# A change to a kernel

A Trainium2 kernel in Tile for eight cores. Each change is traced through the code before it is run; then its result is given, and at the end why.

## The inputs

From the reference program:

~~~python
kernel_name = 'mk_xattn_ffn_d1_seqx_r4_7472c3'
~~~

The reference program's inputs, by name, type and shape, before any split over the cores:

~~~text
x: bfloat16 [64, 128, 512]
ctx_2048: bfloat16 [64, 128, 512]
L0_xattn_Wq: bfloat16 [512, 2048]
L0_xattn_Wk: bfloat16 [512, 512]
L0_xattn_Wv: bfloat16 [512, 512]
L0_xattn_Wo: bfloat16 [2048, 512]
L0_xattn_q_norm_w: bfloat16 [128]
L0_xattn_k_norm_w: bfloat16 [128]
L0_ffn_gate_w: bfloat16 [12, 512]
L0_ffn_w1: bfloat16 [12, 64, 512]
L0_ffn_w2: bfloat16 [12, 512, 64]
L0_ffn_w3: bfloat16 [12, 64, 512]
~~~

## The kernel

This version passes the check below.

~~~python
import concourse.bass as bass
import concourse.tile as tile
from concourse import mybir
from concourse.libnrt import PhysicalAddress, get_dma_mask_from_physical, logical_to_physical_core_id
BF = mybir.dt.bfloat16
F32 = mybir.dt.float32
HF = mybir.dt.float16
U32 = mybir.dt.uint32
ACT = mybir.ActivationFunctionType
ALU = mybir.AluOpType
AX = mybir.AxisListType
P = 128
NB = 8
H = 16
G = 4
D = 512
KT_N = 4
E = 12
F = 64
NF = 6
CAP = 854
LAG = -1.0
DMA_B = 6
DMA_X = 4
GROUPS = [list(range(8))]
POOL = mybir.EngineType.Pool
SP = mybir.EngineType.SP
def input_shard_spec():
    dp = (("core_a", "core_b", "hbm"), None, None)
    return {"x": dp, "ctx_2048": dp}
def kernel(tc, ins, outs):
    nc = tc.nc
    out = outs[0]
    x_d, c_d = ins["x"], ins["ctx_2048"]
    wq_d, wk_d, wv_d, wo_d = (ins["L0_xattn_" + n] for n in ("Wq", "Wk", "Wv", "Wo"))
    gw_d = ins["L0_ffn_gate_w"]
    w1_d, w2_d, w3_d = (ins["L0_ffn_w%d" % i] for i in (1, 2, 3))
    pid = nc.vector.partition_id()
    from contextlib import ExitStack
    with ExitStack() as es:
        def pool(name, bufs=1, **k):
            return es.enter_context(tc.tile_pool(name=name, bufs=bufs, **k))
        cst = pool("cst")
        wp = pool("wp")
        big = pool("big")
        tmp = pool("tmp", bufs=2)
        ps = pool("ps", bufs=2, space=bass.MemoryType.PSUM)
        ident = cst.tile([P, P], BF, name="ident")
        identh = cst.tile([P, P], HF, name="identh")
        ones = cst.tile([P, P], BF, name="ones")
        tri = cst.tile([P, P], BF, name="tri")
        nc.vector.memset(ones[:], 1.0)
        nc.gpsimd.affine_select(identh[:], ones[:], pattern=[[-1, P]], compare_op=ALU.is_equal,
                                fill=0.0, base=0, channel_multiplier=1)
        nc.gpsimd.affine_select(ident[:], ones[:], pattern=[[-1, P]], compare_op=ALU.is_equal,
                                fill=0.0, base=0, channel_multiplier=1)
        nc.gpsimd.affine_select(tri[:], ones[:], pattern=[[1, P]], compare_op=ALU.is_gt,
                                fill=0.0, base=0, channel_multiplier=-1)
        esel = cst.tile([P, NF, 2, F], BF, name="esel")
        onesw = cst.tile([P, NF, 2, F], BF, name="onesw")
        nc.vector.memset(onesw[:], 1.0)
        nc.gpsimd.affine_select(esel[:], onesw[:], pattern=[[-2, NF], [-1, 2], [0, F]],
                                compare_op=ALU.is_equal, fill=0.0, base=0, channel_multiplier=1)
        iota12 = cst.tile([P, E], F32, name="iota12")
        nc.gpsimd.iota(iota12[:], pattern=[[1, E]], base=0, channel_multiplier=0,
                       allow_small_or_imprecise_dtypes=True)
        onesh = cst.tile([8, P], HF, name="onesh")
        nc.vector.memset(onesh[:], 1.0)
        eps6 = cst.tile([P, 1], F32, name="eps6")
        nc.vector.memset(eps6[:], 1e-6)
        eps5 = cst.tile([P, 1], F32, name="eps5")
        nc.vector.memset(eps5[:], 1e-5)
        blob = wp.tile([P, 28672], BF, name="blob", tag="blob")
        wo = blob[:, 0:8192].rearrange("p (h n) -> p h n", h=H)
        kT = blob[:, 8192:12288].bitcast(HF).rearrange("p (b g d) -> p b g d", b=NB, g=G)
        vv = blob[:, 12288:16384].bitcast(HF).rearrange("p (b n) -> p b n", b=NB)
        wk = blob[:, 16384:18432].rearrange("p (k n) -> p k n", k=KT_N)
        wv = blob[:, 18432:20480].rearrange("p (k n) -> p k n", k=KT_N)
        q1 = blob[:, 20480:28672].bitcast(HF).rearrange("p (h t) -> p h t", h=H)
        q0 = wp.tile([P, H, 512], HF, name="q0", tag="q0")
        qTs = [q0[:], q1]
        stg = wp.tile([P, 6144], BF, name="stg", tag="stg")
        cT = stg[:, 0:4096].rearrange("p (k t) -> p k t", k=KT_N)
        xT1 = wp.tile([P, KT_N, 512], HF, name="xT1")
        xTs = [stg[:, 4096:6144].bitcast(HF).rearrange("p (k t) -> p k t", k=KT_N), xT1[:]]
        wq = wp.tile([P, KT_N, H * P], BF, name="wq", tag="wq")
        xb = big.tile([P, NB, D], BF, name="xb")
        def ld_wq(eng, j):
            eng.dma_start(wq[:, :, j * 512:(j + 1) * 512],
                          wq_d[:, j * 512:(j + 1) * 512].rearrange("(k p) n -> p k n", p=P))
        def ld3(eng, dst, src, lo, n):
            eng.dma_start(dst[:, lo:lo + n, :], src[lo:lo + n].rearrange("b s d -> s b d"))
        def ld_cT(b, n):
            nc.sync.dma_start(cT[:, :, b * P:(b + n) * P], c_d[b:b + n].rearrange("b s d -> (b s) d"), transpose=True)
        nc.sync.dma_start(xb[:, 0, :], x_d[0])
        qw = cst.tile([P, 2], BF, name="qw")
        ld3(nc.scalar, xb, x_d, 1, 3)
        nc.scalar.preload_act_table_set("natural_log_exp_and_others")
        ld_cT(0, 2)
        nc.sync.dma_start(wk, wk_d[:, :].rearrange("(k p) n -> p k n", p=P))
        ld_wq(nc.sync, 0)
        nc.scalar.dma_start(qw[:, 0:1], ins["L0_xattn_q_norm_w"][:].rearrange("(p o) -> p o", o=1))
        nc.scalar.dma_start(qw[:, 1:2], ins["L0_xattn_k_norm_w"][:].rearrange("(p o) -> p o", o=1))
        nc.sync.dma_start(wv, wv_d[:, :].rearrange("(k p) n -> p k n", p=P))
        ld_cT(2, 2)
        ld_wq(nc.sync, 1)
        ld_cT(4, 4)
        ld_wq(nc.sync, 2)
        ld3(nc.sync, xb, x_d, 4, 4)
        ld_wq(nc.sync, 3)
        gwn = cst.tile([E, D], BF, name="gwn")
        nc.sync.dma_start(gwn[:], gw_d[:, :])
        wqk = cst.tile([P, 1], F32, name="wqk")
        r2 = tmp.tile([P, KT_N, E * F], BF, name="wraw2", tag="wraw", bufs=2)
        w2T = big.tile([P, NF, D], BF, name="w2T")
        w1T = tmp.tile([P, KT_N, NF * P], BF, name="w1T", tag="wraw", bufs=2)
        def load_late(b):
            if b in (2, 3, 4, 5):
                h = (b - 2) * 4
                nc.vector.tensor_copy(wo[:, h, 0:1], kT[:, b, 0, 0:1])
                nc.sync.dma_start(wo[:, h:h + 4, :], wo_d[h * P:(h + 4) * P, :].rearrange("(h p) n -> p h n", p=P))
            if b in (6, 7):
                k0 = (b - 6) * 2
                nc.vector.tensor_copy(r2[:, k0:k0 + 2, 0:1], kT[:, b, 0:2, 0:1])
                for k in range(k0, k0 + 2):
                    nc.sync.dma_start(r2[:, k, :].rearrange("p (e f) -> p e f", e=E),
                                      w2_d[:, k * P:(k + 1) * P, :].rearrange("e p f -> p e f"))
                for k in range(k0, k0 + 2):
                    nc.sync.dma_start(w2T[:, :, k * P:(k + 1) * P], r2[:, k, :], transpose=True)
            if b == 5:
                nc.vector.tensor_copy(w1T[:, :, 0:NF * P:192], kT[:, b, :, 0:4])
                load_T(w1_d, w1T)
        def load_T(wd, dst):
            rows = wd[:, :, :].rearrange("e f h -> (e f) h")
            for c in range(0, NF * P, 192):
                nc.sync.dma_start(dst[:, :, c:c + 192], rows[c:c + 192, :], transpose=True)
        def mm_ps(name):
            return ps.tile([P, 512], F32, name=name, tag="mm", bufs=3)
        def tr_ps(name, dt=HF):
            return ps.tile([P, 4, P], dt, name=name, tag="tr", bufs=2)
        def rsqrt(dst, src, scale, eps):
            n = src.shape[-1]
            t = tmp.tile([P, 16], F32, name="rs", tag="rs", bufs=4)
            nc.scalar.activation(t[:, :n], src, ACT.Ln, bias=eps[:], scale=scale)
            nc.scalar.activation(dst, t[:, :n], ACT.Exp, scale=-0.5)
        def layernorm(dst, src):
            st = tmp.tile([P, 6], F32, name="st", tag="st")
            mv = tmp.tile([P, 2], F32, name="mv", tag="mv")
            nc.vector.bn_stats(st[:], src)
            nc.vector.bn_aggr(mv[:], st[:])
            rstd = tmp.tile([P, 1], F32, name="rstd", tag="rstd")
            rsqrt(rstd[:], mv[:, 1:2], 1.0, eps5)
            nc.vector.tensor_scalar(dst, src, mv[:, 0:1], rstd[:, 0:1], ALU.subtract, ALU.mult)
        def kv(b):
            kp = mm_ps("ps_kv_kp") if b > 1 else ps.tile([P, 512], F32, name="kp", tag="sc", bufs=2)
            for k in range(KT_N):
                nc.tensor.matmul(kp[:], cT[:, k, b * P:(b + 1) * P], wk[:, k, :], start=k == 0, stop=k == KT_N - 1)
            yield 1.0
            ssk = tmp.tile([P, G], F32, name="ssk", tag="ssk")
            junk = tmp.tile([P, P], BF, name="junk", tag="junk")
            for g in range(G):
                nc.scalar.activation(junk[:], kp[:, g * P:(g + 1) * P], ACT.Square, accum_out=ssk[:, g:g + 1])
            rk = tmp.tile([P, G], F32, name="rk", tag="rk")
            rsqrt(rk[:], ssk[:], 1.0 / P, eps6)
            yield 0.0
            vp = mm_ps("ps_kv_vp")
            for k in range(KT_N):
                nc.tensor.matmul(vp[:], cT[:, k, b * P:(b + 1) * P], wv[:, k, :], start=k == 0, stop=k == KT_N - 1)
            (nc.scalar.copy if b > 1 else nc.vector.tensor_copy)(vv[:, b, :], vp[:])
            kn = tmp.tile([P, G, P], HF, name="kn", tag="kn")
            nc.vector.tensor_tensor(kn[:], kp[:].rearrange("p (g d) -> p g d", g=G),
                                    rk[:, :].unsqueeze(2).broadcast_to([P, G, P]), ALU.mult)
            yield 1.0
            yield LAG
            kT_p = tr_ps("ps_kv_kT_p")
            for g in range(G):
                nc.tensor.transpose(kT_p[:, g, :], kn[:, g, :], identh[:])
            nc.vector.tensor_scalar(kT[:, b, :, :], kT_p[:], wqk[:, 0:1], None, ALU.mult)
            load_late(b)
            yield 0.3
        def xnorm(hf):
            xT = xTs[hf]
            st = tmp.tile([P, 4, 6], F32, name="xst", tag="xst")
            mv = tmp.tile([P, 4, 2], F32, name="xmv", tag="xmv")
            rstd = tmp.tile([P, 4], F32, name="xrstd", tag="xrstd")
            xns = [None] * 4
            def apply(j):
                xns[j] = tmp.tile([P, D], HF, name="xn", tag="xn")
                nc.vector.tensor_scalar(xns[j][:], xb[:, hf * 4 + j, :], mv[:, j, 0:1], rstd[:, j:j + 1],
                                        ALU.subtract, ALU.mult)
                if hf:
                    nc.sync.dma_start(xT[:, :, j * P:(j + 1) * P], xns[j][:], transpose=True)
                    return None
                xp = tr_ps("ps_xnorm_xp")
                for k in range(KT_N):
                    nc.tensor.transpose(xp[:, k, :], xns[j][:, k * P:(k + 1) * P], identh[:])
                return xp
            def evac(j, xp):
                if not hf:
                    (nc.scalar.copy if j < 2 else nc.vector.tensor_copy)(xT[:, :, j * P:(j + 1) * P], xp[:])
            xp = [None] * 4
            for j in range(6):
                if j < 4:
                    stats = nc.vector.bn_stats(st[:, j, :], xb[:, hf * 4 + j, :])
                    if hf:
                        tc.keep_in_program_order(stats)
                    nc.vector.bn_aggr(mv[:, j, :], st[:, j, :])
                    rsqrt(rstd[:, j:j + 1], mv[:, j, 1:2], 1.0, eps5)
                if 0 < j < 5:
                    xp[j - 1] = apply(j - 1)
                if j > 1:
                    evac(j - 2, xp[j - 2])
                yield 0.25
                yield LAG
        rqs = [big.tile([P, 4, H], F32, name="rq%d" % i) for i in range(2)]
        def qgroup(hf, g):
            while "x%d" % hf not in fl.done:
                yield LAG
            q, xT = qTs[hf], xTs[hf]
            sqs = []
            for i in range(4):
                h = 4 * g + i
                qp = mm_ps("ps_qgroup_qp")
                for k in range(KT_N):
                    nc.tensor.matmul(qp[:], wq[:, k, h * P:(h + 1) * P], xT[:, k, :], start=k == 0, stop=k == KT_N - 1)
                if i % 2 and hf == 0 or i == 1:
                    nc.vector.tensor_copy(q[:, h, :], qp[:])
                else:
                    nc.scalar.copy(q[:, h, :], qp[:])
                sq = tmp.tile([P, 512], BF, name="sq", tag="sq", bufs=6)
                nc.gpsimd.tensor_tensor(sq[:], q[:, h, :], q[:, h, :], ALU.mult)
                sqs.append(sq)
                yield 1.1
            yield LAG
            sp = ps.tile([P, 4, 4], F32, name="ssq", tag="op", bufs=1)
            for i in range(4):
                for j in range(4):
                    nc.tensor.matmul(sp[:, j, i:i + 1], sqs[i][:, j * P:(j + 1) * P], ones[:, 0:1], start=True, stop=True)
            t = tmp.tile([P, 4, 4], F32, name="qn", tag="qn")
            nc.scalar.activation(t[:], sp[:], ACT.Ln, bias=eps6[:], scale=1.0 / P)
            nc.scalar.activation(rqs[hf][:, :, 4 * g:4 * g + 4], t[:], ACT.Exp, scale=-0.5)
        latest = {}
        def behind(instr, key):
            tc.add_manual_dep(instr.ins, latest[key].ins.name,
                              mybir.DependencyInfo(mybir.DependencyClass.NoSync, mybir.DependencyReason.DATA),
                              reason="order on one engine")
        def score(b, g):
            hf, j = divmod(b, 4)
            q, rq = qTs[hf], rqs[hf]
            sp = ps.tile([P, 4, P], F32, name="sc", tag="sc", bufs=2)
            for i in range(4):
                latest["score"] = nc.tensor.matmul(sp[:, i, :], q[:, g * 4 + i, j * P:(j + 1) * P], kT[:, b, g, :],
                                                   start=True, stop=True)
            mx = tmp.tile([P, 4], F32, name="mx", tag="mx", bufs=4)
            nc.vector.tensor_reduce(mx[:], sp[:], AX.X, ALU.max)
            nb = tmp.tile([P, 4], F32, name="nb", tag="nb", bufs=4)
            nc.vector.scalar_tensor_tensor(nb[:], mx[:], -1.0, rq[:, j, g * 4:g * 4 + 4], ALU.mult, ALU.mult)
            pr = tmp.tile([P, 4, P], HF, name="pr", tag="pr", bufs=3)
            sm = tmp.tile([P, 4], F32, name="sme", tag="sme", bufs=4)
            for i in range(4):
                nc.scalar.activation(pr[:, i, :], sp[:, i, :], ACT.Exp, bias=nb[:, i:i + 1],
                                     scale=rq[:, j, g * 4 + i:g * 4 + i + 1], accum_out=sm[:, i:i + 1])
            return pr, sm
        def normp(pr, sm):
            rs = tmp.tile([P, 4], F32, name="rsm", tag="rsm", bufs=4)
            nc.vector.reciprocal(rs[:], sm[:])
            pn = tmp.tile([P, 4, P], HF, name="pn", tag="pn", bufs=3)
            nc.gpsimd.tensor_tensor(pn[:], pr[:], rs[:, :].unsqueeze(2).broadcast_to([P, 4, P]), ALU.mult)
            return pn
        def transp_dma(pn):
            pT = tmp.tile([P, 4, P], HF, name="pT", tag="pT", bufs=4)
            nc.sync.dma_start(pT[:], pn[:].rearrange("p a b -> p (a b)"), transpose=True)
            return pT
        def transp(pn):
            pp = tr_ps("ps_transp_pp")
            for i in range(4):
                nc.tensor.transpose(pp[:, i, :], pn[:, i, :], identh[:])
            pT = tmp.tile([P, 4, P], HF, name="pT", tag="pT", bufs=4)
            nc.vector.tensor_copy(pT[:], pp[:])
            return pT
        def pv(b, g, pT, oT):
            op = ps.tile([P, 512], F32, name="op", tag="op", bufs=1)
            mm = nc.tensor.matmul(op[:], vv[:, b, g * P:(g + 1) * P], pT[:].rearrange("p a b -> p (a b)"),
                                  start=True, stop=True)
            if b < DMA_B:
                behind(mm, "score")
            (nc.scalar.copy if b >= 4 and g % 2 else nc.vector.tensor_copy)(
                oT[:, g * 4:(g + 1) * 4, :].rearrange("p a b -> p (a b)"), op[:])
        logit = big.tile([P, NB, E], F32, name="logit")
        Msel = big.tile([P, NB, 2, E], BF, name="Msel")
        rw = big.tile([P, NB, 2], F32, name="rw")
        Srun = big.tile([P, NB + 1, 2 * E], BF, name="Srun")
        nc.vector.memset(Srun[:, 0, :], 0.0)
        gpad = big.tile([P, NB, P], BF, name="gpad")
        nc.gpsimd.memset(gpad[:], 0.0)
        gwT = cst.tile([P, KT_N, E], BF, name="gwT")
        def gate_T():
            gp = tr_ps("ps_gate_T_gp", BF)
            for k in range(KT_N):
                nc.tensor.transpose(gp[:, k, 0:E], gwn[:, k * P:(k + 1) * P], ident[0:E, 0:E])
            nc.vector.tensor_copy(gwT[:], gp[:, :, 0:E])
            yield 0.2
        if8 = big.tile([P, NB, 2], F32, name="if8")
        m8 = big.tile([P, NB, 8], F32, name="m8")
        i8 = big.tile([P, NB, 8], U32, name="i8")
        def wo_ln(b, oT):
            wp_ = mm_ps("ps_wo_ln_wp_")
            for h in range(H):
                nc.tensor.matmul(wp_[:], oT[:, h, :], wo[:, h, :], start=h == 0, stop=h == H - 1)
                if h % 4 == 3 and h < 15:
                    yield 1.05
            nc.vector.tensor_tensor(x1[:, b, :], wp_[:], xb[:, b, :], ALU.add)
            st = tmp.tile([P, 6], F32, name="st", tag="st")
            mv = tmp.tile([P, 2], F32, name="mv", tag="mv")
            nc.vector.bn_stats(st[:], x1[:, b, :])
            nc.vector.bn_aggr(mv[:], st[:])
            rstd = tmp.tile([P, 1], F32, name="rstd", tag="rstd")
            rsqrt(rstd[:], mv[:, 1:2], 1.0, eps5)
            yield 1.05
            yield LAG
            xf = tmp.tile([P, D], F32, name="xf", tag="xf")
            nc.vector.tensor_scalar(xf[:], x1[:, b, :], mv[:, 0:1], rstd[:, 0:1], ALU.subtract, ALU.mult)
            xn = tmp.tile([P, 2, D], HF, name="xhl", tag="xhl")
            (nc.vector if b == 7 else nc.gpsimd).tensor_copy(xn[:, 0, :], xf[:])
            (nc.vector if b == 7 else nc.gpsimd).tensor_tensor(xn[:, 1, :], xf[:], xn[:, 0, :], ALU.subtract)
            t = slice(b * P, (b + 1) * P)
            if b < DMA_X:
                nc.sync.dma_start(xn2T[:, :, t], xn[:].rearrange("p a d -> p (a d)"), transpose=True)
                return
            else:
                yield LAG
                for a in range(2):
                    xp = tr_ps("ps_wo_ln_xp")
                    for k in range(KT_N):
                        nc.tensor.transpose(xp[:, k, :], xn[:, a, k * P:(k + 1) * P], identh[:])
                    (nc.scalar.copy if a and b < 7 else nc.vector.tensor_copy)(xn2T[:, a * KT_N:(a + 1) * KT_N, t], xp[:])
                    yield 0.3
                    yield LAG
            yield from logits(b)
        def logits(b):
            t = slice(b * P, (b + 1) * P)
            lp = ps.tile([P, E], F32, name="lg", tag="op", bufs=1)
            for k in range(2 * KT_N):
                mm = nc.tensor.matmul(lp[:], xn2T[:, k, t], gwT[:, k % KT_N, :], start=k == 0, stop=k == 2 * KT_N - 1)
                if k == 0 and b < DMA_X:
                    behind(mm, "score")
            lg = logit[:, b, :]
            nc.vector.tensor_copy(lg, lp[:])
            nc.vector.max(m8[:, b, :], lp[:])
            nc.vector.max_index(i8[:, b, :], m8[:, b, :], lg)
            yield 0.2
        def route(b0, n):
            s = slice(b0, b0 + n)
            nc.vector.tensor_copy(if8[:, s, :], i8[:, s, 0:2])
            nc.vector.tensor_tensor(Msel[:, s].rearrange("p b s e -> p (b s) e"),
                                    iota12[:].unsqueeze(1).broadcast_to([P, 2 * n, E]),
                                    if8[:, s, :].rearrange("p b s -> p (b s)").unsqueeze(2).broadcast_to([P, 2 * n, E]),
                                    ALU.is_equal)
            for b in range(b0, b0 + n):
                nc.vector.tensor_tensor(Srun[:, b + 1, :], Srun[:, b, :], Msel[:, b].rearrange("p s e -> p (s e)"), ALU.add)
        def route_w(b0, n):
            s = slice(b0, b0 + n)
            d = tmp.tile([P, NB, 2], F32, name="dl", tag="dl")
            nc.vector.tensor_tensor(d[:, 0:n, 0], m8[:, s, 1], m8[:, s, 0], ALU.subtract)
            ex = nc.scalar.activation(d[:, 0:n, 1], d[:, 0:n, 0], ACT.Exp)
            nc.vector.tensor_scalar(d[:, 0:n, 0], d[:, 0:n, 1], 1.0, None, ALU.add)
            nc.vector.reciprocal(rw[:, s, 0], d[:, 0:n, 0])
            nc.vector.tensor_tensor(rw[:, s, 1], rw[:, s, 0], d[:, 0:n, 1], ALU.mult)
            return ex
        def stage1(lo, n, hT, on_pool, on_dve=0):
            t = slice(lo * P, (lo + n) * P)
            for i in range(NF):
                ap_ = mm_ps("ps_stage1_a")[:, 0:n * P]
                for k in range(KT_N):
                    nc.tensor.matmul(ap_, w1T[:, k, i * P:(i + 1) * P], xn2T[:, k, t], start=k == 0, stop=k == KT_N - 1)
                a = tmp.tile([P, 512], BF, name="a", tag="sq", bufs=6)
                (nc.vector.tensor_copy if i < on_dve else nc.scalar.copy)(a[:, 0:n * P], ap_)
                yield 0.265 * n
                bp = mm_ps("ps_stage1_b")[:, 0:n * P]
                for k in range(KT_N):
                    nc.tensor.matmul(bp, w3T[:, k, i * P:(i + 1) * P], xn2T[:, k, t], start=k == 0, stop=k == KT_N - 1)
                if on_pool:
                    bs = tmp.tile([P, 512], BF, name="b", tag="sq", bufs=6)
                    nc.scalar.copy(bs[:, 0:n * P], bp)
                    nc.gpsimd.tensor_tensor(hT[:, i, :], bs[:, 0:n * P], a[:, 0:n * P], ALU.mult)
                else:
                    nc.vector.tensor_tensor(hT[:, i, :], bp, a[:, 0:n * P], ALU.mult)
                yield 0.265 * n
        class Filler:
            def __init__(self):
                self.lanes, self.asleep = [[], [], []], set()
                self.done, self.rr, self.debt = set(), 0, 0.0
            def add(self, lane, name, gen):
                self.lanes[lane].append((name, gen))
            def step(self):
                self.rr ^= 1
                for ln in (self.rr, self.rr ^ 1, 2):
                    lane, i = self.lanes[ln], 0
                    while i < min(2, len(lane)):
                        name, gen = lane[i]
                        if name in self.asleep:
                            i += 1
                            continue
                        try:
                            c = next(gen)
                        except StopIteration:
                            lane.pop(i)
                            self.done.add(name)
                            continue
                        if c != LAG:
                            return c
                        self.asleep.add(name)
                        i += 1
                return None
            def spend(self, us):
                self.asleep.clear()
                self.debt += us
                while self.debt > 0:
                    c = self.step()
                    if c is None:
                        self.debt = 0
                        return
                    self.debt -= c
            def busy(self):
                return bool(self.lanes[0] or self.lanes[1])
            def need(self, *names):
                while not all(n in self.done for n in names):
                    assert self.busy(), names
                    self.spend(1.0)
            def drain(self):
                while self.busy():
                    self.spend(1.0)
        fl = Filler()
        pre = tc.manual_schedule(engines={mybir.EngineType.PE, mybir.EngineType.Activation, mybir.EngineType.DVE})
        pre.__enter__()
        warm = mm_ps("warm")
        def warmup(n):
            for _ in range(n):
                nc.tensor.matmul(warm[:], ones[:], onesw[:].rearrange("p i a f -> p (i a f)")[:, 0:512], start=True, stop=True)
        warmup(8)
        xs, k0, k1 = xnorm(0), kv(0), kv(1)
        def adv(gen, n=1):
            for _ in range(n):
                next(gen, None)
        adv(xs, 6)
        adv(k0)
        adv(xs, 2)
        adv(k0)
        adv(k1)
        adv(xs, 4)
        adv(k1)
        nc.vector.scalar_tensor_tensor(wqk[:], qw[:, 0:1], P ** -0.5, qw[:, 1:2], ALU.mult, ALU.mult)
        fl.done.add("x0")
        fl.add(0, "q00", qgroup(0, 0))
        fl.add(1, "k0", k0)
        fl.add(1, "k1", k1)
        fl.need("q00")
        pre.__exit__(None, None, None)
        fl.need("k0", "k1")
        for g in range(1, 4):
            fl.add(0, "q0%d" % g, qgroup(0, g))
            if g == 1:
                fl.add(0, "x1", xnorm(1))
        for g in range(4):
            fl.add(0, "q1%d" % g, qgroup(1, g))
        for b in range(2, 4):
            fl.add(1, "k%d" % b, kv(b))
        for b in range(4, 8):
            fl.add(1, "k%d" % b, kv(b))
        fl.add(1, "gw", gate_T())
        oTs = {}
        pend = []
        def slot(item, us):
            pend.append([item, None])
            if item is not None:
                pend[-1][1] = score(*item)
            fl.spend(us * 0.35)
            if len(pend) > 1 and pend[-2][0] is not None:
                pend[-2][1] = normp(*pend[-2][1])
                if pend[-2][0][0] < DMA_B:
                    pend[-2][1] = transp_dma(pend[-2][1])
            if len(pend) > 3 and pend[-4][0] is not None:
                b, g = pend[-4][0]
                if g == 0:
                    if b >= 4:
                        fl.need("o%d" % (b - 4))
                    oTs[b] = tmp.tile([P, H, P], HF, name="oT", tag="oT", bufs=4)
                pv(b, g, pend[-4][1], oTs[b])
                if g == G - 1:
                    done_attn(b)
            fl.spend(us * 0.35)
            if len(pend) > 2 and pend[-3][0] is not None and pend[-3][0][0] >= DMA_B:
                pend[-3][1] = transp(pend[-3][1])
            fl.spend(us * 0.3)
        def done_attn(b):
            if b >= 4:
                fl.add(0, "o%d" % b, wo_ln(b, oTs[b]))
        for g in range(G):
            fl.need("q0%d" % g)
            if g == 3:
                fl.need("k7")
                w3T = tmp.tile([P, KT_N, NF * P], BF, name="w3T", tag="wraw", bufs=2)
                load_T(w3_d, w3T)
            for j in range(4):
                fl.need("k%d" % j)
                slot((j, g), 2.6)
        fl.need("q10")
        x1 = big.tile([P, NB, D], F32, name="x1")
        before = cst.tile([8, P], HF, name="before")
        nc.vector.tensor_copy(before[:], tri[0:8, bass.ds(pid, 1)].broadcast_to([8, P]))
        order = [(b, g) for g in range(G) for b in (4, 5)] + [(b, g) for b in (6, 7) for g in range(G)]
        xn2T = wp.tile([P, 2 * KT_N, NB * P], HF, name="xn2T", tag="q0")
        hT = wp.tile([P, 2, NF, 512], BF, name="hT", tag="stg")
        hT0, hT1 = hT[:, 0], hT[:, 1]
        PARTS = [(0, 4, hT0), (4, 2, hT1[:, :, 0:256]), (6, 1, hT1[:, :, 256:384]), (7, 1, hT1[:, :, 384:512])]
        def hid(b):
            return (hT0, hT1)[b // 4][:, :, b % 4 * P:(b % 4 + 1) * P]
        first = stage1(0, 4, hT0, True)
        second = stage1(*PARTS[1], False, 2)
        for n, (b, g) in enumerate(order):
            fl.need("q1%d" % g)
            if n in (1, 3, 5, 7):
                o = n // 2
                fl.add(0, "o%d" % o, wo_ln(o, oTs[o]))
            if n - 6 in (1, 3, 5, 7):
                o = (n - 6) // 2
                fl.need("o%d" % o)
                fl.add(1, "l%d" % o, logits(o))
            slot((b, g), 2.0)
            if n == 12:
                fl.need("o3")
                fl.add(2, "s0", first)
            if n == 14:
                fl.need("l3")
                route(0, 4)
        for i in range(3):
            slot(None, 1.1)
        fl.need("o4", "o5", "o6")
        route(4, 3)
        every = cst.tile([8, 2 * E], HF, name="every")
        nc.vector.tensor_copy(every[:], Srun[0:8, 7, :])
        fl.drain()
        route(7, 1)
        with tc.high_priority(400):
            cp = ps.tile([P, 2 * E], F32, name="cp", tag="op", bufs=1)
            nc.tensor.matmul(cp[:], ones[:], Srun[:, NB, :], start=True, stop=True)
            mine = cst.tile([1, 2 * E], HF, name="mine")
            nc.vector.tensor_copy(mine[:], cp[0:1, :])
        with tc.collective(replica_groups=GROUPS, shared_outs=[every[:]], sems=1) as cc:
            (recv,) = cc.sems
            inc = cc.remote_dma_broadcast_einops(every[:], mine[:], remote_sem=recv, repeat="R p f -> S (R p) f")
            cc.wait_inc(recv, inc, acquire=[every[:]])
        last_exp = route_w(0, 8)
        Mrw = big.tile([P, NB, 2, E], F32, name="Mrw")
        nc.vector.tensor_tensor(Mrw[:].rearrange("p b s e -> p (b s) e"), Msel[:].rearrange("p b s e -> p (b s) e"),
                                rw[:].rearrange("p b s -> p (b s)").unsqueeze(2).broadcast_to([P, 2 * NB, E]), ALU.mult)
        pos = ps.tile([P, NB, 2 * E], F32, name="pos", tag="op", bufs=1)
        nc.tensor.matmul(pos[:], ones[:], Srun[:, 0:NB, :], start=True, stop=False)
        nc.tensor.matmul(pos[:], tri[:], Msel[:].rearrange("p b s e -> p b (s e)"), start=False, stop=False)
        def sc_ps():
            return ps.tile([P, 512], F32, name="scw", tag="sc", bufs=2)
        def silu(hT, i):
            si = nc.scalar.activation(hT[:, i, :], hT[:, i, :], ACT.Silu)
            tc.add_manual_dep(si.ins, last_exp.ins.name,
                              mybir.DependencyInfo(mybir.DependencyClass.NoSync, mybir.DependencyReason.DATA),
                              reason="one activation table switch")
        for _ in first:
            pass
        for i in range(NF):
            silu(hT0, i)
        def hidden(p, gen, i0, i1):
            for i in range(i0, i1):
                next(gen)
                next(gen)
                silu(PARTS[p][2], i)
        hidden(1, second, 0, 2)
        with tc.high_priority(400):
            nc.tensor.matmul(pos[:, :, E:], onesh[:], every[:, 0:E].unsqueeze(1).broadcast_to([8, NB, E]), start=False, stop=False)
            nc.tensor.matmul(pos[:], before[:], every[:].unsqueeze(1).broadcast_to([8, NB, 2 * E]), start=False, stop=True)
            keep = big.tile([P, NB, 2, E], F32, name="keep")
            gT = big.tile([P, NB, P], BF, name="gT")
            for q4 in range(2):
                s = slice(q4 * 4, q4 * 4 + 4)
                nc.vector.scalar_tensor_tensor(keep[:, s].rearrange("p b s e -> p (b s e)"), pos[:, s].rearrange("p b e -> p (b e)"),
                                               float(CAP), Mrw[:, s].rearrange("p b s e -> p (b s e)"), ALU.is_lt, ALU.mult)
                nc.vector.tensor_tensor(gpad[:, s, 0:E], keep[:, s, 0, :], keep[:, s, 1, :], ALU.add)
                tp = tr_ps("ps_gate_tp", BF)
                for j in range(4):
                    nc.tensor.transpose(tp[:, j, :], gpad[:, q4 * 4 + j, :], ident[:])
                nc.vector.tensor_copy(gT[:, s, :], tp[:])
        def stage2(b):
            hT = hid(b)
            for i0 in range(0, NF, 3):
                gp = sc_ps()[:, 0:3 * P].rearrange("p (i t) -> p i t", i=3)
                for i in range(3):
                    nc.tensor.matmul(gp[:, i, :], esel[:, i0 + i, :, :].rearrange("p a f -> p (a f)"), gT[:, b, :],
                                     start=True, stop=True)
                h = hT[:, i0:i0 + 3, :]
                nc.vector.tensor_tensor(h, gp, h, ALU.mult)
        def stage3(b, cols=((0, D),)):
            hT = hid(b)
            for c0, c1 in cols:
                yp = mm_ps("ps_stage3_yp")[:, 0:c1 - c0]
                for i in range(NF):
                    nc.tensor.matmul(yp, hT[:, i, :], w2T[:, i, c0:c1], start=i == 0, stop=i == NF - 1)
                nc.vector.tensor_tensor(xb[:, b, c0:c1], yp, x1[:, b, c0:c1], ALU.add)
        stage2(0)
        hidden(1, second, 2, 3)
        stage2(1)
        stage3(0)
        hidden(1, second, 3, 4)
        stage2(2)
        stage3(1)
        hidden(1, second, 4, 5)
        stage2(3)
        stage3(2)
        hidden(1, second, 5, 6)
        stage3(3)
        six, seven = stage1(*PARTS[2], False), stage1(*PARTS[3], False)
        stage2(4)
        hidden(2, six, 0, 2)
        stage2(5)
        stage3(4)
        hidden(2, six, 2, 5)
        stage3(5)
        hidden(2, six, 5, 6)
        stage2(6)
        hidden(3, seven, 0, 2)
        stage3(6)
        hidden(3, seven, 2, 6)
        stage2(7)
        stage3(7, ((0, 256), (256, D)))
        land = wp.tile([P, 7, NB, D], BF, name="land", tag="blob")
        PIECES = [(b, 0, D) for b in range(7)] + [(7, 0, 256), (7, 256, D)]
        with tc.collective(replica_groups=GROUPS, shared_outs=[land[:]], sems=len(PIECES)) as cc:
            for arm in tc.SwitchCoreId([POOL, SP], n=128):
                rank = arm.logical % 8
                me = arm.pa
                zero = logical_to_physical_core_id(arm.logical - rank)
                zpa = PhysicalAddress.from_phys(zero)
                mask = get_dma_mask_from_physical(me.phys, zero)
                if rank == 0:
                    cc.wait_entry_barrier(synchronizes=[land[:]])
                    tot_inc = 0
                    for r in range(1, 8):
                        src = logical_to_physical_core_id(arm.logical + r)
                        tot_inc += bin(get_dma_mask_from_physical(src, zero)).count("1")
                    rows = out[:, :, :].rearrange("(r b) s d -> s r b d", b=NB)
                    for p, (b, c0, c1) in enumerate(PIECES):
                        nc.sync.dma_start(out[b, :, c0:c1], xb[:, b, c0:c1])
                        cc.wait_inc(cc.sems[p], tot_inc, acquire=[land[:, :, b, c0:c1]])
                        for r0, r1 in ((0, 4), (4, 7)):
                            nc.sync.dma_start(rows[:, r0 + 1:r1 + 1, b, c0:c1], land[:, r0:r1, b, c0:c1])
                else:
                    for p, (b, c0, c1) in enumerate(PIECES):
                        cc.remote_dma(land[:, rank - 1, b, c0:c1], xb[:, b, c0:c1], remote_sem=cc.sems[p],
                                      pid=zpa.pnc, routing_id=zpa.rid, dma_engine_mask=mask)
~~~

## The check

Each version is built for the chip and then run in the instruction-level simulator with its race detector on. The run must end, and the outputs must be finite and agree with the reference within bounds. A version can fail by a data race, a semaphore race, a deadlock, NaN or inf, wrong values, a read of memory that it has not written, or a refusal by the build. The simulator fills memory that was never written with NaN and refuses most reads of bytes that still belong to an earlier tile. Tile gives a tile its slot at its first write; tiles of one tag take their slots in the order in which the code first writes them, while other ready work may be reordered; a deadlock over slots is found when the kernel is built.

## Change 1, to the kernel above

~~~diff
--- before.py
+++ after.py
@@ -21,7 +21,7 @@
 CAP = 854
 LAG = -1.0
 DMA_B = 6
-DMA_X = 4
+DMA_X = 5
 GROUPS = [list(range(8))]
 POOL = mybir.EngineType.Pool
 SP = mybir.EngineType.SP
~~~

### Trace

1. The diff has one hunk: `DMA_X = 4` becomes `DMA_X = 5`. `DMA_X` is read at two places: `if b < DMA_X` in `wo_ln`, and `if k == 0 and b < DMA_X` in `logits`. Only block b = 4 changes side. Touched: `xn2T[:, :, 512:640]`, tags "xhl" and "tr", the "op" tag through `logits`, and `logit`, `m8`, `i8` at index 4. No shape or size changes.

2. `wo_ln` for b = 4, by hand. Sixteen matmuls accumulate in a "mm" tile, `x1[:, 4, :]` is written, and statistics give `rstd`. Then `xf` and `xn` (`[P, 2, 512]` fp16) are formed on GpSimd. Before, b = 4 went to the `else` arm: two `tr_ps` tiles, eight transposes, two copies, then `yield from logits(b)`. Now it takes `nc.sync.dma_start(xn2T[:, :, t], ..., transpose=True)` and `return`.

3. Is that DMA legal? The source is `[128, 1024]` of a 2-byte type in SBUF, the destination `[128, 8, 128]` in SBUF, issued from SP. The Trainium skill's DMA page asks for HWDGE, a 2-byte dtype, an SBUF destination and a partition count that is a multiple of 16; all hold. Column offset 512 of fp16 is 1024 bytes, so 32-byte alignment is kept relative to the tile. Blocks 0 to 3 have the same form at offsets 0 to 384.

4. Could two transposing streams overlap? Every `transpose=True` DMA in the printed code is issued on `nc.sync`, hence a single stream. As to the later broadcast of `mine`, Tile serializes transposes against remote-DMA sends. This suspicion ends there.

5. Slots: the "tr" tag loses two allocations at b = 4, so no new holder appears. `xn` keeps tag "xhl" with two buffers and is released when its DMA ends, which waits on nothing later. `fl.need("o4", "o5", "o6")` is met once `wo_ln(4)` returns: `StopIteration` puts "o4" into `done`. No new cycle.

6. The `return` also skips `yield from logits(b)`. Who calls `logits` for a DMA block? Only the loop: `if n - 6 in (1, 3, 5, 7): o = (n - 6) // 2 ... fl.add(1, "l%d" % o, logits(o))`. Trips: n = 7 gives o = 0, n = 9 gives 1, n = 11 gives 2, n = 13 gives 3. `order` has 8 + 8 = 16 entries, so n ends at 15, and n - 6 = 9 is not in the tuple. No trip gives o = 4. `done_attn(4)` adds only "o4". Blocks 5, 6 and 7 still reach `logits` in their own generators. So `logits(4)` is never traced, and the changed `behind` test is never reached with b = 4.

7. The only writers of the affected bytes are in `logits`: `nc.vector.tensor_copy(lg, lp[:])`, `nc.vector.max(m8[:, b, :], lp[:])` and `nc.vector.max_index(i8[:, b, :], ...)`. There is no memset of `m8` or `i8`. They are single tiles of pool "big", which stays open for the whole kernel. Thus `m8[:, 4, :]` and `i8[:, 4, :]` are unwritten.

8. Readers. `route(4, 3)` does `nc.vector.tensor_copy(if8[:, s, :], i8[:, s, 0:2])` with s = 4:7, reading `i8[:, 4]`. This is U32, so a NaN fill pattern converts to a finite large number; comparison with `iota12` (0 to 11) would leave `Msel[:, 4]` at zero. That first read need not show a NaN.

9. `route_w(0, 8)` subtracts `m8[:, s, 0]` from `m8[:, s, 1]` over all eight blocks. `m8` is fp32, so block 4 gives NaN in `d`. Exp keeps NaN (the Trainium skill's ScalarE page measures NaN to NaN), and `rw[:, 4]` is NaN. `Mrw = Msel * rw` is then NaN even where `Msel` is 0. `keep` multiplies by it, `gpad[:, 4]` is NaN, and `gT`, `stage2(4)` and `xb[:, 4]` follow into `out`.

10. Remaining: `stage1(4, 2, ...)` reads `xn2T` 512:768; block 4 there is written by the DMA, so the hidden part is sound.

11. Weighing: the missing `logits(4)` is certain on every schedule. Its effect is an unwritten read, in `i8` first and then in `m8`. Since unwritten memory is filled with NaN and only an earlier tile's bytes are refused, the forecast symptom is NaN in the routing weights of block 4, with an explicit unwritten-read report as the close alternative.

Verdict before the run: it produces NaN or inf (chance of passing: 2 in 100).

### Result

The version read memory that it had not written, or went out of bounds.

~~~text
concourse.bass_interp.WorkerFailure: Worker process crashed during simulation: 1 (exit code 1), 2 (exit code 1), 3 (exit code 1), 4 (exit code 1), 5 (exit code 1), 6 (exit code 1), 7 (exit code 1), 8 (exit code 1)
Worker 1 raised RuntimeError: Attempt to read data for sbuf tensor i8_171 (id: 38) accessed memory that's partially uninitialized
(The other workers' errors are in this exception's `raised`, and on stderr.)
~~~

## Trying a fix

Step 6 found the fault: `logits(4)` is never traced. The message's `i8_171` is the tile `i8`, "partially uninitialized" because index 4 alone lacks its `max_index`; the read is the one step 8 names, in `route(4, 3)`, before the NaN path of step 9.

~~~diff
--- before.py
+++ after.py
@@ -537,4 +537,7 @@
             slot(None, 1.1)
         fl.need("o4", "o5", "o6")
+        for b in range(4, DMA_X):
+            fl.add(1, "l%d" % b, logits(b))
+            fl.need("l%d" % b)
         route(4, 3)
         every = cst.tile([8, 2 * E], HF, name="every")
~~~

With `DMA_X` at 5 the loop runs once, so `logits(4)` writes `logit`, `m8` and `i8` at index 4 before `route(4, 3)` reads them. One short-lived "op" tile is added after the last `pv`, and its `behind` edge points at an already traced score. The filler may advance "o7" or "s0" further, which changes only the order of work. A slot deadlock or a second hidden fault seems unlikely, so a pass is expected. Chance of passing: 91 in 100.

The patched version passed the check.

The run confirms that tracing `logits(4)` before `route(4, 3)` ends the unwritten read; the patched version was not run on a chip. The patch cures the fault and keeps block 4 on the DMA arm. It gives up interleaving `logits(4)` with the attention slots. Another place would be before the three `slot(None, 1.1)` calls, after a `fl.need("o4")`; no run tried it.

## Why change 1 failed

Every byte of an SBUF tile that a later Vector Engine instruction reads, and that no other core fills, needs a writer traced before it. The rule comes from the check, which refuses a read of memory that the version has not written.

Before the change the two callers of `logits` covered the blocks exactly: the loop took the blocks of the DMA arm, and the `else` arm took the rest through `yield from logits(b)`. The loop's range is fixed by its tuple and does not follow `DMA_X`.

A chip run, not run here, would be harmed: by the code, block 4's expert choice and weights would come from whatever bytes `i8` and `m8` held.

The trace in hindsight. The forecast was not right about the outcome, though it found the cause: it expected NaN in the output, and the simulator stopped at the read. Steps 6, 7 and 8 decided it, and they hold.

True but beside the point: step 8's "That first read need not show a NaN" looks for NaN where the read itself is refused. False: step 2 puts `xf` on GpSimd, but `nc.vector.tensor_scalar(xf[:], ...)` forms it on the Vector engine, and only `xn` is formed on GpSimd for b = 4; nothing turned on this. False: step 11's "only an earlier tile's bytes are refused"; the check also lists "a read of memory that it has not written". Step 9's NaN chain was never reached.

Step 5 found no new slot cycle, and the failing version's build bears that out, since it reached the simulation. The doubts of steps 3 and 4 about the added transpose could not all be settled by that run. The patched version keeps that DMA and passed, so the check raised nothing against it.

To carry over. When a threshold moves a block to an arm that returns early, check that each loop which does the skipped work elsewhere has a trip for that block, and find the first reader of what it would have written.
